# Transformer decoder layer with self-attention, cross-attention and feed-forward over sixteen blocks

A Trainium2 kernel in Tile, and a series of changes to it. Each change is traced through the code, then its result is given.

The tokens are cut into 16 items of 512, and each item has a causal job `a` and a cross job `x` of eight units, run in the sequence `order` with eight steps per job. Each step has an even half, with `row_max` and `max_rows`, and an odd half, with `weigh`, `exponential` and `values`; loads, norms, projections and stores are hung on half-steps by `at`, rank 0 ahead of rank 1. PE fills two PSUM pools of three two-bank tiles and two one-bank tiles, ACT takes exponentials and most evacuations, DVE takes reductions, caps and the other evacuations, Pool takes remainders and norm scalars, and SP takes nearly all DMAs. `tc.manual_schedule` names all five engines, so each works through its instructions in the order of the code. Tiles share slots by tag, and a first write waits until the last reader of the slot's previous tile is done.

## The inputs

The reference program's inputs, by name, type and shape:

~~~text
x: float32 [32, 256, 256]
ctx_1024: float32 [32, 256, 256]
mask_1x1xSxS2_ik0: int32 [1, 1, 256, 256]
L0_attn_Wqa: float32 [256, 64]
L0_attn_Wqb: float32 [64, 256]
L0_attn_Wkva: float32 [256, 32]
L0_attn_Wkvb: float32 [32, 128]
L0_attn_Wout: float32 [256, 256]
L0_attn_bout: float32 [256]
L0_xattn_wq: float32 [256, 256]
L0_xattn_bq: float32 [256]
L0_xattn_wk: float32 [256, 256]
L0_xattn_bk: float32 [256]
L0_xattn_wv: float32 [256, 256]
L0_xattn_bv: float32 [256]
L0_xattn_wo: float32 [256, 256]
L0_xattn_bo: float32 [256]
L0_ffn_w1: float32 [1024, 256]
L0_ffn_b1: float32 [1024]
L0_ffn_w2: float32 [256, 1024]
L0_ffn_b2: float32 [256]
~~~

## The kernel

This version passes the check below.

~~~python
from contextlib import ExitStack
import numpy as np
import concourse.bass as bass
import concourse.tile as tile
from concourse import mybir
from concourse.masks import make_identity
from concourse._compat import with_exitstack
F32 = mybir.dt.float32
F32R = mybir.dt.float32r
BF16 = mybir.dt.bfloat16
F16 = mybir.dt.float16
F8 = mybir.dt.float8e4
I32 = mybir.dt.int32
AF = mybir.ActivationFunctionType
ALU = mybir.AluOpType
AX = mybir.AxisListType
PSUM = bass.MemoryType.PSUM
B, S, E = 32, 256, 256
H, KVH, D = 16, 4, 16
QL, KVL, FF = 64, 32, 1024
P = 128
G = 4
HB = 32
TOK = 2 * S
NI = B * S // TOK
NT = TOK // P
EC = E // P
FC = FF // P
SCALE = D ** -0.5
NEG_CAUSAL = -1.0e30
NEG_MASK = -float(2 ** 32)
HIGHEST = 3.0e38
NO_CAP = float(2 ** 100)
EPS = 1e-5
@with_exitstack
def decoder_layer(
    ctx: ExitStack,
    tc: tile.TileContext,
    x, ctxT, mask,
    w_a, w_q, w_k, w_v, w_out, b_out,
    x_wq, x_bq, x_wk, x_bk, x_wv, x_bv, x_wo, x_bo,
    f_w1, f_b1, f_w2, f_b2,
    cossin, ones2, low, sel,
    out,
):
    nc = tc.nc
    const = ctx.enter_context(tc.tile_pool(name="const", bufs=1))
    act = ctx.enter_context(tc.tile_pool(name="act", bufs=2))
    sm = ctx.enter_context(tc.tile_pool(name="sm", bufs=2))
    p_sc = ctx.enter_context(tc.tile_pool(name="p_sc", bufs=3, space=PSUM))
    p_mm = ctx.enter_context(tc.tile_pool(name="p_mm", bufs=2, space=PSUM))
    def mm_bank(name):
        return p_mm.tile([P, 512], F32, tag="mm", name=name)
    def two_banks(name):
        return p_sc.tile([P, 2, 512], F32, tag="sc", name=name)
    def fetch(t, src):
        nc.sync.dma_start(out=t, in_=src)
        return t
    def load(name, src):
        return fetch(const.tile(list(src.shape), src.dtype, name=name), src)
    def load_x(i):
        xt = act.tile([P, NT, E], F32, tag="x", name=f"x_{i}", bufs=5)
        return fetch(xt, x[i * TOK : (i + 1) * TOK, :].rearrange("(t p) e -> p t e", p=P))
    def load_ctx(i):
        ct = act.tile([P, EC, TOK], F32, tag="ctxT", name=f"ctxT_{i}", bufs=1)
        return fetch(ct, ctxT[:, i * TOK : (i + 1) * TOK].rearrange("(c p) t -> p c t", p=P))
    half = const.tile([P, NT], F32, name="half")
    nc.vector.memset(half, -0.5)
    ident = const.tile([P, P], F32, name="ident")
    make_identity(nc, ident)
    ident_r = const.tile([P, P], F32R, name="ident_r")
    nc.vector.tensor_copy(ident_r, ident)
    mask_t = act.tile([P, 2, 2, S], F32, tag="x", name="mask_t", bufs=5)
    first = load_x(0)
    wa_sb = load("wa_sb", w_a)
    bout_sb = load("bout_sb", b_out)
    wk_f = fetch(sm.tile([P, 2, E], F32, tag="hl", name="wk_f", bufs=3), w_k)
    wq_f = fetch(sm.tile([P, 2, E], F32, tag="hl", name="wq_f", bufs=3), w_q)
    cs_sb = load("cs_sb", cossin)
    wv_f = fetch(sm.tile([P, KVH * D], F32, tag="ms", name="wv_f"), w_v)
    low_sb = load("low_sb", low)
    ones2_f = fetch(sm.tile([P, P], F32, tag="nmT", name="ones2_f"), ones2)
    sel_f = fetch(act.tile([4 * H, 4, P], F32, tag="oT", name="sel_f"), sel)
    wk_s = const.tile([P, 2, E], F32R, name="wk_s")
    wq_s = [const.tile([P, 2, E], F32R, name=f"wq_{h}") for h in "hl"]
    wv_s = const.tile([P, KVH * D], F32R, name="wv_s")
    ones2_sb = const.tile([P, P], F32R, name="ones2_sb")
    sel_sb = const.tile([4 * H, 4, P], F32R, name="sel_sb")
    causal_qk = const.tile([P, S], BF16, name="causal_qk")
    mb_qk = const.tile([P, 2, S], BF16, name="mb_qk")
    cap_kq = const.tile([P, 2, S], BF16, name="cap_kq")
    keep = const.tile([P, S], BF16, name="keep")
    w2_q = const.tile([P, FC, E], F8, name="w2_q")
    b2_q = const.tile([P, E], F16, name="b2_q")
    def latent_weights():
        nc.scalar.copy(wq_s[0], wq_f)
        nc.gpsimd.tensor_tensor(wq_s[1], wq_f, wq_s[0].bitcast(F32), ALU.subtract)
        for w, f in ((wk_s, wk_f), (wv_s, wv_f)):
            hi = sm.tile(list(f.shape), F32R, tag="t", name="hi_w")
            nc.scalar.copy(hi, f)
            nc.vector.scalar_tensor_tensor(w, hi.bitcast(F32), low_sb, f, ALU.mult, ALU.add)
    def score_constants():
        nc.vector.tensor_copy(ones2_sb, ones2_f)
        nc.gpsimd.tensor_copy(sel_sb, sel_f)
        tri_f = sm.tile([P, S], F32, tag="t", name="tri_f")
        nc.gpsimd.memset(tri_f, 0.0)
        nc.gpsimd.affine_select(
            out=tri_f, in_=tri_f, compare_op=ALU.is_ge, fill=NEG_CAUSAL,
            base=P, pattern=[[-1, S]], channel_multiplier=1,
        )
        nc.vector.tensor_copy(causal_qk, tri_f)
    def striped(name, shape, n, column):
        tiles = []
        for i in range(n):
            t = const.tile(shape, F32, name=f"{name}_{i}")
            nc.gpsimd.memset(t, 0.0)
            if column is not None:
                nc.gpsimd.memset(t[:, :, :, column : column + 1], 1.0)
            tiles.append(t)
        return tiles
    maxima = [t.bitcast(F32R) for t in striped("maxima", [P, 2, 4, HB], 2, None)]
    v_self = striped("v_self", [P, NT, KVH, HB], 1, 1)[0]
    v_cross = striped("v_cross", [P, NT, H, HB], 1, 1)[0]
    mask_sb = mask_t[:, 0].bitcast(I32)
    w2_f = [
        act.tile([P, FC // 2, E], F32, tag=tag, name=f"w2_f{h}", bufs=1)
        for h, tag in enumerate(("hq", "xnF"))
    ]
    b2_f = sm.tile([P, E], F32, tag="y16", name="b2_f", bufs=1)
    later = {}
    for name, src in (
        ("xwk", x_wk), ("xbk", x_bk), ("xwv", x_wv), ("xbv", x_bv), ("wout", w_out),
        ("xwq", x_wq), ("xbq", x_bq), ("xwo", x_wo), ("xbo", x_bo), ("w1", f_w1), ("b1", f_b1),
    ):
        later[name] = (const.tile(list(src.shape), src.dtype, name=f"{name}_sb"), src)
    xwk_sb, xbk_sb, xwv_sb, xbv_sb, wout_sb, xwq_sb, xbq_sb, xwo_sb, xbo_sb, w1_sb, b1_sb = (
        t for t, _ in later.values()
    )
    def fetch_later(*names):
        for n in names:
            fetch(*later[n])
    def fetch_mask():
        fetch(mask_sb, mask.rearrange("(c p) k -> p c k", p=P))
    def fetch_w2(h):
        fetch(w2_f[h], f_w2[:, h * FC // 2 : (h + 1) * FC // 2, :])
        if h == 1:
            fetch(b2_f, f_b2)
    def cross_mask():
        masked = mask_t[:, 1]
        nc.vector.tensor_scalar(masked, mask_sb, 0.0, None, ALU.is_equal)
        allm = const.tile([P, 2], F32, name="allm")
        nc.vector.tensor_reduce(allm, masked, AX.X, ALU.min)
        keep_c = const.tile([P, 2], F32, name="keep_c")
        nc.vector.tensor_scalar(keep_c, allm, -1.0, 1.0, ALU.mult, ALU.add)
        keep_t = act.tile([P, 3, P], F32, tag="oT", name="keep_t")
        nc.vector.memset(keep_t[:, 2], 1.0)
        for c in range(2):
            nc.vector.tensor_scalar(
                masked[:, c, :], masked[:, c, :], keep_c[:, c : c + 1], NEG_MASK,
                ALU.mult, ALU.mult,
            )
            nc.vector.tensor_scalar(
                keep_t[:, c], keep_t[:, 2], keep_c[:, c : c + 1], None, ALU.mult
            )
        nc.vector.tensor_copy(mb_qk, masked)
        return masked, keep_t
    def cross_mask_rows(masked):
        ps = mm_bank("ps_mb")
        for kc in range(2):
            for qc in range(2):
                nc.tensor.transpose(
                    ps[:, kc * S + qc * P : kc * S + (qc + 1) * P],
                    masked[:, qc, kc * P : (kc + 1) * P], ident,
                )
        nc.vector.tensor_scalar(
            cap_kq.rearrange("p c q -> p (c q)"), ps, NO_CAP / -NEG_MASK, NO_CAP, ALU.mult, ALU.add
        )
    def kept_rows(keep_t):
        ps = mm_bank("ps_keep")
        for c in range(2):
            nc.tensor.matmul(
                ps[:, c * P : (c + 1) * P], keep_t[:, c], ident, start=True, stop=True
            )
        nc.vector.tensor_copy(keep, ps[:, :S])
    def values_bias():
        rows = act.tile([P, 3, P], F32, tag="oT", name="bias_rows")
        nc.vector.memset(rows[:, 2], 1.0)
        ps = mm_bank("ps_bias")
        for c in range(EC):
            nc.vector.tensor_scalar(rows[:, c], rows[:, 2], xbv_sb[:, c : c + 1], None, ALU.mult)
            nc.tensor.matmul(
                ps[:, :E], rows[:, c], xwo_sb[:, c, :], start=(c == 0), stop=(c == EC - 1)
            )
        nc.vector.tensor_tensor(xbo_sb, ps[:, :E], xbo_sb, ALU.add)
    def quantized(h):
        nc.vector.tensor_copy(
            w2_q[:, h * FC // 2 : (h + 1) * FC // 2, :], w2_f[h], saturate=False
        )
        if h == 1:
            nc.vector.tensor_copy(b2_q, b2_f)
    class Norm:
        def __init__(self, xin, name):
            self.x, self.name = xin, name
            self.stats = sm.tile([P, NT, 6], F32, tag="stats", name=f"stats_{name}")
            self.mv = sm.tile([P, NT, 2], F32, tag="mv", name=f"mv_{name}")
            self.ve = sm.tile([P, NT], F32, tag="ve", name=f"ve_{name}")
            self.rstd = sm.tile([P, NT], F32, tag="rstd", name=f"rstd_{name}")
            self.shift = sm.tile([P, NT], F32, tag="shift", name=f"shift_{name}")
            self.xn = act.tile([P, NT, E], F32, tag="xn", name=f"xn_{name}", bufs=1)
        def moments(self, t2):
            two = slice(2 * t2, 2 * t2 + 2)
            for t in range(2 * t2, 2 * t2 + 2):
                nc.vector.bn_stats(self.stats[:, t, :], self.x[:, t, :])
                nc.vector.bn_aggr(self.mv[:, t, :], self.stats[:, t, :])
            nc.gpsimd.tensor_scalar(self.ve[:, two], self.mv[:, two, 1], EPS, None, ALU.add)
            nc.gpsimd.tensor_tensor(self.rstd[:, two], self.ve[:, two], half[:, two], ALU.pow)
            nc.gpsimd.tensor_scalar(self.ve[:, two], self.mv[:, two, 0], -1.0, None, ALU.mult)
            nc.gpsimd.tensor_tensor(self.shift[:, two], self.ve[:, two], self.rstd[:, two], ALU.mult)
        def scaled(self, t2, row):
            two = slice(2 * t2, 2 * t2 + 2)
            for t in range(2 * t2, 2 * t2 + 2):
                nc.scalar.activation(
                    self.xn[:, t, :], self.x[:, t, :], AF.Identity,
                    bias=self.shift[:, t : t + 1], scale=self.rstd[:, t : t + 1],
                )
            if row is not None:
                nc.gpsimd.tensor_tensor(
                    self.x[:, two, :], self.x[:, two, :],
                    row.unsqueeze(1).to_broadcast([P, 2, E]), ALU.add,
                )
    def transposed(xn, xnT, c, name):
        ps = mm_bank(f"ps_T_{name}_{c}")
        for t in range(NT):
            nc.tensor.transpose(ps[:, t * P : (t + 1) * P], xn[:, t, c * P : (c + 1) * P], ident)
        nc.scalar.copy(xnT[:, c, :], ps)
    def spread(job, t, part, e):
        queue = nc.scalar if job.first and e == 1 else nc.sync
        queue.dma_start(out=t, in_=part[e * 64 : (e + 1) * 64])
    def queries(job, c, hl):
        for e in range(2):
            g = 2 * c + e
            t = act.tile([P, TOK], F32R, tag=f"q{g}{job.set}", name=f"q{g}_{job.name}", bufs=1)
            rows = t.bitcast(F32).rearrange("(r s) t -> s r t", s=2)
            for s in range(2):
                spread(job, rows[s], hl[:, s, :].bitcast(F32), e)
            job.q[g] = t
    def keys(job, c, hl):
        for e in range(2):
            g = 2 * c + e
            t = act.tile([P, 2, TOK], F32R, tag=f"k{g}{job.set}", name=f"k{g}_{job.name}", bufs=1)
            rows = t.bitcast(F32).rearrange("(r s) h t -> s r h t", s=2)
            for s in range(2):
                spread(job, rows[s], hl.bitcast(F32), e)
            job.k[g] = [t[:, h, :] for h in range(2)]
    def halves(name):
        return sm.tile([P, 2, TOK], F32R, tag="hl", name=f"hl_{name}", bufs=3)
    def split(name, r, n=P):
        hl = halves(name)
        nc.scalar.copy(hl[:n, 0, :], r[:n])
        nc.gpsimd.tensor_tensor(hl[:n, 1, :], r[:n], hl[:n, 0, :].bitcast(F32), ALU.subtract)
        return hl
    def rope(name, parts, a, b, r):
        ps = mm_bank(f"ps_r_{name}")
        for m in range(2):
            for n, w in enumerate(parts):
                nc.tensor.matmul(
                    ps[:, m * S : (m + 1) * S], w[:, m, :], a[:, b * S : (b + 1) * S],
                    start=(n == 0), stop=(n == len(parts) - 1),
                )
        t = sm.tile([P, 2, S], F32, tag="t", name=f"t_{name}")
        nc.vector.tensor_tensor(t, ps.rearrange("p (m s) -> p m s", m=2), cs_sb, ALU.mult)
        nc.gpsimd.tensor_tensor(r[:, b * S : (b + 1) * S], t[:, 0, :], t[:, 1, :], ALU.add)
    def dense_pair(ps, t2, lhs, w, chunks):
        for t in range(2):
            for c in range(chunks):
                o = (2 * t2 + t) * P
                nc.tensor.matmul(
                    ps[:, t * E : (t + 1) * E], lhs[:, c, o : o + P], w[:, c, :],
                    start=(c == 0), stop=(c == chunks - 1),
                )
    class Job:
        def __init__(self, name, n, causal):
            self.name, self.set, self.causal, self.first = name, n % 2, causal, n == 0
            self.q, self.k = {}, {}
            self.num = {}
            self.mx, self.nmT, self.wT = {}, {}, {}
    units = [(g, b) for g in range(G) for b in range(2)]
    turn = [0]
    def row_max(job, u):
        g, b = units[u]
        mx = maxima[turn[0] % len(maxima)]
        turn[0] += 1
        pts = [two_banks(f"s1_{job.name}_{u}_{hp}") for hp in range(2)]
        for c in range(2):
            w = (c + 1) * P if job.causal else S
            for n, k_ in enumerate(job.k[g]):
                for j in range(4):
                    r = j * HB
                    nc.tensor.matmul(
                        pts[j // 2][:, j % 2, c * S : c * S + w],
                        job.q[g][r : r + HB, b * S + c * P : b * S + (c + 1) * P],
                        k_[r : r + HB, b * S : b * S + w],
                        start=(c == 0 and n == 0), stop=(c == 1 and n == 1),
                    )
        m = sm.tile([P, 2, 4], F32, tag="m", name=f"m_{job.name}_{u}")
        for j in range(4):
            for c in range(2):
                w = (c + 1) * P if job.causal else S
                ms = sm.tile([P, S], F32, tag="ms", name=f"ms_{job.name}_{u}_{j}_{c}")
                nc.vector.tensor_tensor_reduce(
                    ms[:, :w], pts[j // 2][:, j % 2, c * S : c * S + w],
                    causal_qk[:, S - w :] if job.causal else mb_qk[:, c, :],
                    -1.0, HIGHEST, ALU.add, ALU.min, m[:, c, j : j + 1],
                )
        nc.gpsimd.tensor_copy(mx[:, :, :, 0], m)
        nc.gpsimd.tensor_tensor(
            mx[:, :, :, 1], m, mx.bitcast(F32)[:, :, :, 0], ALU.subtract
        )
        job.mx[u] = mx
    def max_rows(job, u):
        mx = job.mx.pop(u)
        ps = mm_bank(f"ps_max_{job.name}_{u}")
        for c in range(2):
            nc.tensor.matmul(
                ps[:, c * P : (c + 1) * P], mx[:, c].rearrange("p j r -> p (j r)"), ident_r,
                start=True, stop=True,
            )
        nmT = sm.tile([P, S], F32R, tag="nmT", name=f"nmT_{job.name}_{u}")
        nc.scalar.copy(nmT, ps[:, :S])
        job.nmT[u] = nmT
    waiting = []
    def catch_up():
        cap = cap_kq.rearrange("p c q -> p (c q)").unsqueeze(1).to_broadcast([P, 2, 2 * S])
        while waiting:
            wT = waiting.pop(0)
            nc.vector.tensor_tensor(wT, wT, cap, ALU.min)
    def weigh(job, u):
        g, b = units[u]
        nmT = job.nmT.pop(u)
        pts = [two_banks(f"s2_{job.name}_{u}_{hp}") for hp in range(2)]
        for c in range(2):
            q0 = c * P if job.causal else 0
            kc = slice(b * S + c * P, b * S + (c + 1) * P)
            for n in range(3):
                for j in range(4):
                    r = j * HB
                    nc.tensor.matmul(
                        pts[j // 2][:, j % 2, c * S : c * S + S - q0],
                        job.k[g][n][r : r + HB, kc] if n < 2 else ones2_sb[r : r + HB, :],
                        job.q[g][r : r + HB, b * S + q0 : (b + 1) * S]
                        if n < 2 else nmT[r : r + HB, q0:S],
                        start=(c == 0 and n == 0), stop=(c == 1 and n == 2),
                    )
        job.wT[u] = pts
    def exponential(job, u, hp):
        n = S + P if job.causal else 2 * S
        for pt in [job.wT[u][hp]]:
            wT = sm.tile([P, 2, 2 * S], F32, tag=f"wT{hp}", name=f"wT_{job.name}_{u}_{hp}", bufs=3)
            nc.scalar.activation(wT[:, :, :n], pt[:, :, :n], AF.Exp, scale=SCALE)
            if job.causal:
                for jj in range(2):
                    o = wT[:, jj, :].rearrange("p (c x) -> p c x", c=4)[:, ::2, :]
                    nc.gpsimd.affine_select(
                        out=o, in_=o, compare_op=ALU.is_ge, fill=0.0, base=0,
                        pattern=[[0, 2], [1, P]], channel_multiplier=-1,
                    )
            else:
                waiting.append(wT)
            job.wT[u][hp] = wT
    def values(job, u):
        g, b = units[u]
        av = mm_bank(f"av_{job.name}_{u}")
        wTs = job.wT.pop(u)
        for c in range(2):
            q0 = c * P if job.causal else 0
            for j in range(4):
                head = g if job.causal else 4 * g + j
                nc.tensor.matmul(
                    av[j * HB : (j + 1) * HB, q0:S],
                    job.v[:, 2 * b + c, head, :],
                    wTs[j // 2][:, j % 2, c * S : c * S + S - q0],
                    start=(c == 0), stop=(c == 1),
                )
        if b == 0:
            job.num[g] = sm.tile([P, TOK], F32, tag="num", name=f"num_{job.name}_{g}")
        nc.scalar.copy(job.num[g][:, b * S : (b + 1) * S], av[:, :S])
        if b == 1:
            gather(job, g, job.num.pop(g))
    def gather(job, g, num):
        if g == 0:
            job.oT = act.tile([P, EC, TOK], F32, tag="oT", name=f"oT_{job.name}")
            job.den = sm.tile([2 * H, S], F32, tag="den", name=f"den_{job.name}", bufs=1)
        for b in range(2):
            nc.sync.dma_start(
                out=job.den[b * H + 4 * g : b * H + 4 * g + 4, :],
                in_=num[1::HB, b * S : (b + 1) * S],
            )
        nc.sync.dma_start(
            out=job.oT[g % 2 * 64 : g % 2 * 64 + 64, g // 2, :],
            in_=num.rearrange("(r s) t -> s r t", s=2)[0],
        )
    def invert(job):
        job.rec_f = sm.tile([2 * H, S], F32, tag="rec", name=f"rec_{job.name}", bufs=1)
        nc.vector.reciprocal(job.rec_f, job.den)
    def rounded(job):
        job.rec = sm.tile([4 * H, S], F32R, tag="rechl", name=f"rechl_{job.name}", bufs=1)
        hi = job.rec[: 2 * H]
        nc.scalar.copy(hi, job.rec_f)
        nc.gpsimd.tensor_tensor(job.rec[2 * H :], job.rec_f, hi.bitcast(F32), ALU.subtract)
    def divide(job, c):
        ps = mm_bank(f"ps_d_{job.name}_{c}")
        for b in range(2):
            nc.tensor.matmul(
                ps[:, b * S : (b + 1) * S], sel_sb[:, 2 * c + b, :], job.rec,
                start=True, stop=True,
            )
        nc.vector.tensor_tensor(job.oT[:, c, :], ps, job.oT[:, c, :], ALU.mult)
    jobs, steps = [], []
    order = [("a", 0), ("a", 1)]
    for i in range(NI - 2):
        order += [("x", i), ("a", i + 2)]
    order += [("x", NI - 2), ("x", NI - 1)]
    where = {}
    for n, (kind, i) in enumerate(order):
        job = Job(f"{kind}{i}", n, kind == "a")
        where[kind, i] = (8 * n, job)
        steps += [(job, u) for u in range(8)]
    places = {}
    def at(pos, fn, rank=0):
        places.setdefault(round(2 * pos), []).append((rank, fn))
    def entries(i):
        s0, ja = where["a", i]
        c0, jx = where["x", i]
        st = {}
        tight = i in (0, NI - 1)
        def load():
            st["x"] = first if i == 0 else load_x(i)
        def ln(name, t2, pos, pos2):
            def moments():
                if t2 == 0:
                    st["norm"] = Norm(st["x"], f"{name}{i}")
                st["norm"].moments(t2)
            def scaled():
                st["norm"].scaled(t2, {"a": bout_sb, "x": xbo_sb, "f": None}[name])
            at(pos + (0 if name == "a" else 0.5), moments, 1)
            at(pos2, scaled, 1)
        def tr(name):
            def run():
                tag = "xnF" if name == "f" else "xnT"
                st["xnT"] = act.tile([P, EC, TOK], F32, tag=tag, name=f"xnT_{name}{i}", bufs=1)
                for c in range(EC):
                    transposed(st["norm"].xn, st["xnT"], c, f"{name}{i}")
            return run
        def lat():
            ps = mm_bank(f"ps_lat_{i}")
            for c in range(EC):
                nc.tensor.matmul(
                    ps[: QL + KVL, :], wa_sb[:, c, :], st["xnT"][:, c, :],
                    start=(c == 0), stop=(c == EC - 1),
                )
            n = QL + KVL
            r = sm.tile([P, TOK], F32, tag="r", name=f"rlat_{i}")
            nc.scalar.copy(r[:n], ps[:n])
            hl = split(f"lat_{i}", r, n).bitcast(F32)
            st["lq"] = sm.tile([P, TOK], F32R, tag="lq", name=f"lq_{i}", bufs=1)
            st["lk"] = sm.tile([P, TOK], F32R, tag="lk", name=f"lk_{i}", bufs=1)
            for s in range(4):
                nc.sync.dma_start(
                    out=st["lk"].bitcast(F32)[s * KVL : (s + 1) * KVL], in_=hl[QL:n, s % 2, :]
                )
            for s in range(2):
                nc.sync.dma_start(
                    out=st["lq"].bitcast(F32)[s * QL : (s + 1) * QL], in_=hl[:QL, s, :]
                )
        def rotated(kind, c, pos):
            def run():
                r = st[kind, c] = sm.tile([P, TOK], F32, tag="r", name=f"r{kind}_{i}_{c}")
                parts = [w[:, :, c * P : (c + 1) * P] for w in (wq_s if kind == "q" else [wk_s])]
                for b in range(2):
                    rope(f"{kind}{i}_{c}_{b}", parts, st["l" + kind], b, r)
            def behind():
                (keys if kind == "k" else queries)(ja, c, split(f"{kind}{i}_{c}", st[kind, c]))
            at(pos, run)
            at(pos + 0.5, behind, 1)
        def value():
            ja.v = v_self
            ps = mm_bank(f"ps_v_{i}")
            for t in range(NT):
                nc.tensor.matmul(
                    ps[:, t * KVH * D : (t + 1) * KVH * D],
                    st["lk"][:, t * P : (t + 1) * P], wv_s, start=True, stop=True,
                )
            nc.scalar.copy(
                ja.v[:, :, :, 0::2],
                ps[:, : NT * KVH * D].rearrange("p (t h d) -> p t h d", t=NT, h=KVH),
            )
        def out_proj(job, w, t2):
            def run():
                ps = mm_bank(f"ps_o_{job.name}_{t2}")
                dense_pair(ps, t2, job.oT, w, EC)
                y = st["x"][:, 2 * t2 : 2 * t2 + 2, :].rearrange("p t e -> p (t e)")
                nc.vector.tensor_tensor(y, ps, y, ALU.add)
            return run
        def ctx_in():
            st["ctx"] = load_ctx(i)
        def xkey(c, pos):
            def run():
                ps = mm_bank(f"ps_xk_{i}_{c}")
                for k in range(EC):
                    nc.tensor.matmul(
                        ps, xwk_sb[:, k, c * P : (c + 1) * P], st["ctx"][:, k, :],
                        start=(k == 0), stop=(k == EC - 1),
                    )
                r = st["xk", c] = sm.tile([P, TOK], F32, tag="r", name=f"rxk_{i}_{c}")
                nc.scalar.activation(r, ps, AF.Identity, bias=xbk_sb[:, c : c + 1])
            at(pos, run)
            at(pos + 0.5, lambda: keys(jx, c, split(f"xk{i}_{c}", st["xk", c])), 1)
        def xvalue(t2):
            def run():
                jx.v = v_cross
                ps = mm_bank(f"ps_xv_{i}_{t2}")
                dense_pair(ps, t2, st["ctx"], xwv_sb, EC)
                for t in range(2):
                    nc.scalar.copy(
                        jx.v[:, 2 * t2 + t, :, 0::2],
                        ps[:, t * E : (t + 1) * E].rearrange("p (h d) -> p h d", h=H),
                    )
            return run
        def xquery(c, pos):
            def run():
                ps = mm_bank(f"ps_xq_{i}_{c}")
                for k in range(EC):
                    nc.tensor.matmul(
                        ps, xwq_sb[:, k, c * P : (c + 1) * P], st["xnT"][:, k, :],
                        start=(k == 0), stop=(k == EC - 1),
                    )
                r = st["x", c] = sm.tile([P, TOK], F32, tag="r", name=f"rx_{i}_{c}")
                nc.scalar.activation(r, ps, AF.Identity, bias=xbq_sb[:, c : c + 1])
                rb = r.rearrange("p (b s) -> p b s", b=2)
                nc.gpsimd.tensor_tensor(
                    rb, rb, keep.unsqueeze(1).to_broadcast([P, 2, S]), ALU.mult
                )
            at(pos, run)
            at(pos + 0.5, lambda: queries(jx, c, split(f"xq{i}_{c}", st["x", c])), 1)
        def hidden(f):
            def run():
                if f == 0:
                    st["hq"] = act.tile([P, FC, TOK], F8, tag="hq", name=f"hq_{i}", bufs=1)
                ps = mm_bank(f"ps_h_{i}_{f}")
                for c in range(EC):
                    nc.tensor.matmul(
                        ps, w1_sb[:, c, f * P : (f + 1) * P], st["xnT"][:, c, :],
                        start=(c == 0), stop=(c == EC - 1),
                    )
                nc.scalar.activation(
                    st["hq"][:, f, :], ps, AF.Relu, bias=b1_sb[:, f : f + 1], saturate=False
                )
            return run
        def final(t2, pos):
            def run():
                ps = mm_bank(f"ps_y_{i}_{t2}")
                dense_pair(ps, t2, st["hq"], w2_q, FC)
                y16 = sm.tile([P, 2, E], F16, tag="y16", name=f"y16_{i}_{t2}", bufs=1)
                nc.vector.tensor_tensor(
                    y16, ps.rearrange("p (t e) -> p t e", t=2),
                    b2_q.unsqueeze(1).to_broadcast([P, 2, E]), ALU.add,
                )
                y = st["x"][:, 2 * t2 : 2 * t2 + 2, :]
                nc.gpsimd.tensor_tensor(y, y, y16, ALU.add)
            def store():
                o = i * TOK + 2 * t2 * P
                nc.sync.dma_start(
                    out=out[o : o + 2 * P, :].rearrange("(t p) e -> p t e", p=P),
                    in_=st["x"][:, 2 * t2 : 2 * t2 + 2, :],
                )
            at(pos, run)
            at(pos + 0.5, store, 1)
        if i == 0:
            p = dict(load=-16, m=(-14, -13.5), n=(-13, -12.5), tr=-12, lat=-11, k=(-9, 0.5), q=(-8, 1.5), v=2.5)
        elif i == 1:
            p = dict(load=-20, m=(-8, -7), n=(-7.5, -6.5), tr=-6, lat=-5, k=(-3.5, -1.5), q=(-2.5, -0.5), v=2.5)
        else:
            p = dict(load=-27, m=(-20, -18), n=(-16.5, -15.5), tr=-14, lat=-13, k=(-11.5, -6.5), q=(-10.5, -5.5), v=1)
        at(s0 + p["load"], load)
        for c in range(2):
            ln("a", c, s0 + p["m"][c], s0 + p["n"][c])
        at(s0 + p["tr"], tr("a"))
        at(s0 + p["lat"], lat)
        for c in range(EC):
            for kind in "kq":
                rotated(kind, c, s0 + p[kind][c])
        at(s0 + p["v"], value)
        if i in (0, NI - 1):
            p = dict(inv=11.5, div=12.5, o=(13, 13.5), n=(13.5, 14), tr=14.5, q=(-1, -0.5), k=(-5, -4), ctx=-8, v=(3.5, 4))
            if i == 0:
                p.update(ctx=-13, v=(-2, 0))
        else:
            p = dict(inv=12, div=14.5, o=(15.5, 16.5), n=(18.5, 18.5), tr=20, q=(-3, -1), k=(-8, 1), ctx=-13, v=(-2, 0))
            if i == NI - 2:
                p.update(k=(-8, -1.5), v=(-2, -0.5))
        p.update({
            NI - 2: dict(inv2=13, div2=14.5, o2=(15.5, 16.5), n2=(16.5, 17.5), tr2=18, h=[18.5 + f / 2 for f in range(FC)], y=(23.5, 24)),
            NI - 1: dict(inv2=12.5, div2=14, o2=(14.5, 15), n2=(15, 15.5), tr2=16.5, h=[17 + f / 2 for f in range(FC)], y=(21, 21.5)),
        }.get(i, dict(inv2=13, div2=14.5, o2=(15.5, 16.5), n2=(16.5, 17.5), tr2=18, h=(19, 19.5, 20, 20.5, 21, 21.5, 22, 23), y=(25.5, 26.5))))
        at(s0 + p["inv"], lambda: invert(ja), 1)
        at(s0 + p["inv"] + 0.5, lambda: rounded(ja), 1)
        at(c0 + p["ctx"], ctx_in)
        at(c0 + p["inv2"], lambda: invert(jx), 1)
        at(c0 + p["inv2"] + 0.5, lambda: rounded(jx), 1)
        for c in range(EC):
            at(s0 + p["div"], lambda c=c: divide(ja, c))
            at(s0 + p["o"][c], out_proj(ja, wout_sb, c))
            ln("x", c, s0 + p["o"][c], s0 + p["n"][c])
            xquery(c, c0 + p["q"][c])
            xkey(c, c0 + p["k"][c])
            at(c0 + p["v"][c], xvalue(c))
            at(c0 + p["div2"], lambda c=c: divide(jx, c))
            at(c0 + p["o2"][c], out_proj(jx, xwo_sb, c))
            ln("f", c, c0 + p["o2"][c], c0 + p["n2"][c])
            final(c, c0 + p["y"][c])
        at(s0 + p["tr"], tr("x"))
        at(c0 + p["tr2"], tr("f"))
        for f in range(FC):
            at(c0 + p["h"][f], hidden(f))
    for i in range(NI):
        entries(i)
    at(-11.5, latent_weights)
    at(-9.5, score_constants)
    at(-1, fetch_mask)
    at(0.5, lambda: fetch_later("xwk", "xbk", "xwv", "xbv"))
    at(2.5, lambda: fetch_later("wout", "xwq", "xbq", "xwo", "xbo"))
    for h in range(2):
        at(4 + h, lambda h=h: fetch_w2(h))
    at(6, lambda: fetch_later("w1", "b1"))
    found = []
    at(4, lambda: found.extend(cross_mask()))
    at(5, lambda: cross_mask_rows(found[0]))
    at(5.5, lambda: kept_rows(found[1]))
    at(6.5, values_bias)
    for h in range(2):
        at(7.5 + h, lambda h=h: quantized(h))
    ctx.enter_context(tc.manual_schedule(engines={mybir.EngineType.PE, mybir.EngineType.DVE, mybir.EngineType.Activation, mybir.EngineType.Pool, mybir.EngineType.SP}))
    n = len(steps)
    sums = {}
    for k, (job, u) in enumerate(steps):
        sums.setdefault(k + (3 if job.causal else 4), []).append((job, u))
    for p in range(min(places), max(places) + 1):
        s, b = p // 2, p % 2
        got = lambda lag: steps[s - lag] if s >= 0 and 0 <= s - lag < n else None
        if b == 0:
            if got(0):
                row_max(*got(0))
            if got(1):
                max_rows(*got(1))
        else:
            if got(2):
                weigh(*got(2))
                exponential(*got(2), 0)
            for unit in sums.get(s, []):
                values(*unit)
            if got(2):
                exponential(*got(2), 1)
        for rank in range(2):
            for r, fn in places.get(p, []):
                if r == rank:
                    fn()
            if b == 0 and rank == 0:
                catch_up()
def _column(b):
    return np.ascontiguousarray(b.reshape(-1, P).T)
def _chunks(w):
    return np.ascontiguousarray(w.reshape(-1, P, w.shape[1]).transpose(1, 0, 2))
def _swap(w):
    return w.reshape(w.shape[0], -1, 2)[:, :, ::-1].reshape(w.shape)
def _both(w):
    return np.ascontiguousarray(np.stack([w, _swap(w)], axis=1))
def _constants():
    inv = (np.float32(1.0) / np.float32(10000.0) ** (np.arange(0, D, 2, dtype=np.float32) / np.float32(D))).astype(np.float32)
    f = np.outer(np.arange(S, dtype=np.float32), inv).astype(np.float32)
    cs = np.zeros((P // D, D, 2, S), np.float32)
    c, s = np.cos(f).T, np.sin(f).T
    cs[:, 0::2, 0], cs[:, 1::2, 0] = c, c
    cs[:, 0::2, 1], cs[:, 1::2, 1] = -s, s
    sel = np.zeros((2, 2, 2, 8, 2, 2, 8, D), np.float32)
    for b in range(2):
        for c in range(2):
            for h in range(8):
                sel[:, b, c, h, c, b, h] = 1.0
    low = np.zeros((P, 1), np.float32)
    low[2 * KVL :] = -1.0
    ones2 = np.zeros((4, HB, P), np.float32)
    ones2[:, :2] = 1.0
    return {"cossin": cs.reshape(P, 2, S), "ones2": ones2.reshape(P, P), "low": low, "sel": sel.reshape(4 * H, 4, P)}
def _layout(a):
    wkvb = a["L0_attn_Wkvb"].reshape(KVL, KVH, D, 2)
    every = lambda b: np.ascontiguousarray(np.broadcast_to(b, (P, b.shape[0])))
    return {
        "x": a["x"].reshape(B * S, E),
        "ctxT": np.ascontiguousarray(a["ctx_1024"].reshape(B * S, E).T),
        "mask": a["mask_1x1xSxS2_ik0"].reshape(S, S),
        "w_a": _chunks(np.concatenate([a["L0_attn_Wqa"], a["L0_attn_Wkva"]], axis=1)),
        "w_q": np.tile(_both(a["L0_attn_Wqb"]), (2, 1, 1)),
        "w_k": np.tile(_both(np.repeat(wkvb[..., 0], H // KVH, axis=1).reshape(KVL, H * D)), (4, 1, 1)),
        "w_v": np.tile(wkvb[..., 1].reshape(KVL, KVH * D), (4, 1)),
        "w_out": _chunks(a["L0_attn_Wout"]),
        "b_out": every(a["L0_attn_bout"]),
        "x_wq": _chunks(a["L0_xattn_wq"].T),
        "x_bq": _column(a["L0_xattn_bq"]),
        "x_wk": _chunks(a["L0_xattn_wk"].T),
        "x_bk": _column(a["L0_xattn_bk"]),
        "x_wv": _chunks(a["L0_xattn_wv"].T),
        "x_bv": _column(a["L0_xattn_bv"]),
        "x_wo": _chunks(a["L0_xattn_wo"].T),
        "x_bo": every(a["L0_xattn_bo"]),
        "f_w1": _chunks(a["L0_ffn_w1"].T),
        "f_b1": np.ascontiguousarray(a["L0_ffn_b1"].reshape(FC, P).T),
        "f_w2": _chunks(a["L0_ffn_w2"].T),
        "f_b2": every(a["L0_ffn_b2"]),
        **_constants(),
    }
def kernel(**inputs):
    import concourse.bacc as _bacc
    from concourse.bass_utils import run_bass_kernel_spmd as _run
    arrays = _layout({k: np.asarray(v) for k, v in inputs.items()})
    nc = _bacc.Bacc("TRN2", target_bir_lowering=False, num_devices=1)
    feeds, args = {}, []
    for name, v in arrays.items():
        v = np.ascontiguousarray(v)
        feeds[f"in_{name}"] = v
        args.append(
            nc.dram_tensor(f"in_{name}", v.shape, mybir.dt.from_np(v.dtype), kind="ExternalInput").ap()
        )
    args.append(nc.dram_tensor("out_y", (B * S, E), F32, kind="ExternalOutput").ap())
    with tile.TileContext(nc) as tc:
        decoder_layer(tc, *args)
    r = _run(nc, [feeds], core_ids=[0])
    return r.results[0]["out_y"].reshape(B, S, E)
~~~

## The check

Each version is built for the chip and then run in the instruction-level simulator with its race detector on. The run must end, and the outputs must be finite and agree with the reference within bounds. A version can fail by a data race (a PSUM bank conflict among them), a semaphore race, a deadlock, NaN or inf, wrong values, a read of memory that it has not written, or a refusal by the build. The simulator fills memory that was never written with NaN and refuses most reads of bytes that still belong to an earlier tile. Tile gives a tile its slot at its first write; tiles of one tag take their slots in the order in which the code first writes them, while other ready work may be reordered; a deadlock over slots is found when the kernel is built.

## Change 1, to the kernel above

~~~diff
--- before.py
+++ after.py
@@ -62,7 +62,10 @@
         xt = act.tile([P, NT, E], F32, tag="x", name=f"x_{i}", bufs=5)
         return fetch(xt, x[i * TOK : (i + 1) * TOK, :].rearrange("(t p) e -> p t e", p=P))
     def load_ctx(i):
-        ct = act.tile([P, EC, TOK], F32, tag="ctxT", name=f"ctxT_{i}", bufs=1)
+        ct = act.tile(
+            [P, EC, TOK], F32, name=f"ctxT_{i}",
+            **(dict(tag="x", bufs=5) if i == NI - 1 else dict(tag="ctxT", bufs=1)),
+        )
         return fetch(ct, ctxT[:, i * TOK : (i + 1) * TOK].rearrange("(c p) t -> p c t", p=P))
     half = const.tile([P, NT], F32, name="half")
     nc.vector.memset(half, -0.5)
@@ -201,11 +204,11 @@
     class Norm:
         def __init__(self, xin, name):
             self.x, self.name = xin, name
-            self.stats = sm.tile([P, NT, 6], F32, tag="stats", name=f"stats_{name}")
-            self.mv = sm.tile([P, NT, 2], F32, tag="mv", name=f"mv_{name}")
-            self.ve = sm.tile([P, NT], F32, tag="ve", name=f"ve_{name}")
-            self.rstd = sm.tile([P, NT], F32, tag="rstd", name=f"rstd_{name}")
-            self.shift = sm.tile([P, NT], F32, tag="shift", name=f"shift_{name}")
+            self.stats = sm.tile([P, NT, 6], F32, tag="stats", name=f"stats_{name}", bufs=3)
+            self.mv = sm.tile([P, NT, 2], F32, tag="mv", name=f"mv_{name}", bufs=3)
+            self.ve = sm.tile([P, NT], F32, tag="ve", name=f"ve_{name}", bufs=3)
+            self.rstd = sm.tile([P, NT], F32, tag="rstd", name=f"rstd_{name}", bufs=3)
+            self.shift = sm.tile([P, NT], F32, tag="shift", name=f"shift_{name}", bufs=3)
             self.xn = act.tile([P, NT, E], F32, tag="xn", name=f"xn_{name}", bufs=1)
         def moments(self, t2):
             two = slice(2 * t2, 2 * t2 + 2)
@@ -415,11 +418,11 @@
                 start=True, stop=True,
             )
         nc.vector.tensor_tensor(job.oT[:, c, :], ps, job.oT[:, c, :], ALU.mult)
-    jobs, steps = [], []
-    order = [("a", 0), ("a", 1)]
-    for i in range(NI - 2):
-        order += [("x", i), ("a", i + 2)]
-    order += [("x", NI - 2), ("x", NI - 1)]
+    steps = []
+    order = [("a", 0), ("a", 1), ("a", 2), ("x", 0), ("x", 1)]
+    for i in range(3, NI - 1):
+        order += [("a", i), ("x", i - 1)]
+    order[-1:] = [("a", NI - 1), ("x", NI - 3), ("x", NI - 2), ("x", NI - 1)]
     where = {}
     for n, (kind, i) in enumerate(order):
         job = Job(f"{kind}{i}", n, kind == "a")
@@ -432,7 +435,6 @@
         s0, ja = where["a", i]
         c0, jx = where["x", i]
         st = {}
-        tight = i in (0, NI - 1)
         def load():
             st["x"] = first if i == 0 else load_x(i)
         def ln(name, t2, pos, pos2):
@@ -575,12 +577,15 @@
                 )
             at(pos, run)
             at(pos + 0.5, store, 1)
-        if i == 0:
-            p = dict(load=-16, m=(-14, -13.5), n=(-13, -12.5), tr=-12, lat=-11, k=(-9, 0.5), q=(-8, 1.5), v=2.5)
-        elif i == 1:
-            p = dict(load=-20, m=(-8, -7), n=(-7.5, -6.5), tr=-6, lat=-5, k=(-3.5, -1.5), q=(-2.5, -0.5), v=2.5)
-        else:
-            p = dict(load=-27, m=(-20, -18), n=(-16.5, -15.5), tr=-14, lat=-13, k=(-11.5, -6.5), q=(-10.5, -5.5), v=1)
+        p = dict(load=-27, m=(-20, -18), n=(-16.5, -15.5), tr=-14, lat=-13, k=(-11.5, -6.5), q=(-10.5, -5.5), v=1)
+        p.update({
+            0: dict(load=-16, m=(-14, -13.5), n=(-13, -12.5), tr=-12, lat=-11, k=(-9, 0.5), q=(-8, 1.5), v=2.5),
+            1: dict(load=-20, m=(-8, -7), n=(-7.5, -6.5), tr=-6, lat=-5, k=(-3.5, -1.5), q=(-2.5, -0.5), v=2.5),
+            2: dict(load=-19, m=(-11, -10), n=(-9.5, -8.5), tr=-8, lat=-7, k=(-5.5, -2.5), q=(-4.5, -1.5), v=2.5),
+            4: dict(n=(-15, -14.5)),
+            5: dict(load=-24),
+            NI - 1: dict(m=(-17, -15), n=(-13.5, -12.5), tr=-12, lat=-11, k=(-9.5, -5.5), q=(-8.5, -4.5), v=2.5),
+        }.get(i, {}))
         at(s0 + p["load"], load)
         for c in range(2):
             ln("a", c, s0 + p["m"][c], s0 + p["n"][c])
@@ -590,18 +595,17 @@
             for kind in "kq":
                 rotated(kind, c, s0 + p[kind][c])
         at(s0 + p["v"], value)
-        if i in (0, NI - 1):
-            p = dict(inv=11.5, div=12.5, o=(13, 13.5), n=(13.5, 14), tr=14.5, q=(-1, -0.5), k=(-5, -4), ctx=-8, v=(3.5, 4))
-            if i == 0:
-                p.update(ctx=-13, v=(-2, 0))
-        else:
-            p = dict(inv=12, div=14.5, o=(15.5, 16.5), n=(18.5, 18.5), tr=20, q=(-3, -1), k=(-8, 1), ctx=-13, v=(-2, 0))
-            if i == NI - 2:
-                p.update(k=(-8, -1.5), v=(-2, -0.5))
+        p = dict(inv=12, div=14.5, o=(15.5, 16.5), n=(18.5, 18.5), tr=20, q=(-3, -1), k=(-8, 1), ctx=-13, v=(-2, 0))
+        p.update(inv2=13, div2=14.5, o2=(15.5, 16.5), n2=(16.5, 17.5), tr2=18, h=(19, 19.5, 20, 20.5, 21, 21.5, 22, 23), y=(25.5, 26.5))
+        eight = lambda pos: [pos + f / 2 for f in range(FC)]
         p.update({
-            NI - 2: dict(inv2=13, div2=14.5, o2=(15.5, 16.5), n2=(16.5, 17.5), tr2=18, h=[18.5 + f / 2 for f in range(FC)], y=(23.5, 24)),
-            NI - 1: dict(inv2=12.5, div2=14, o2=(14.5, 15), n2=(15, 15.5), tr2=16.5, h=[17 + f / 2 for f in range(FC)], y=(21, 21.5)),
-        }.get(i, dict(inv2=13, div2=14.5, o2=(15.5, 16.5), n2=(16.5, 17.5), tr2=18, h=(19, 19.5, 20, 20.5, 21, 21.5, 22, 23), y=(25.5, 26.5))))
+            0: dict(ctx=-21, k=(-8, -4), v=(-3, -2), inv2=12, div2=13.5, o2=(14.5, 15), n2=(15.5, 16), tr2=16.5, h=eight(17.5), y=(22.5, 23.5)),
+            1: dict(ctx=-9, k=(-6, -4), v=(3.5, 4)),
+            2: dict(ctx=-11, inv=16, div=18.5, o=(19.5, 20.5), n=(26.5, 26.5), tr=28),
+            NI - 3: dict(k=(-8, -5), v=(-3, -2), inv2=12, div2=13.5, o2=(14.5, 15), n2=(15.5, 16), tr2=16.5, h=eight(17), y=(21.5, 22)),
+            NI - 2: dict(ctx=-9, k=(-7, -5), v=(3.5, 4), inv2=12, div2=13.5, o2=(14.5, 15), n2=(15.5, 16), tr2=16.5, h=eight(17), y=(22.5, 23)),
+            NI - 1: dict(ctx=-14, k=(-7, -5), v=(3.5, 4), inv2=12, div2=13.5, o2=(14, 14.5), n2=(14.5, 15), tr2=16, h=eight(17.5), y=(22, 22.5)),
+        }.get(i, {}))
         at(s0 + p["inv"], lambda: invert(ja), 1)
         at(s0 + p["inv"] + 0.5, lambda: rounded(ja), 1)
         at(c0 + p["ctx"], ctx_in)
~~~

This change reorders the attention jobs, retimes loads, norms and projections, puts the last context tile under tag `x`, and gives the norm statistics three slots. Two things are to be checked: whether every load into tag `x` follows, on the SP queue, the store that frees its slot, and whether the last reads of single-slot `den` and `lk` never depend on work queued behind their next writes.

Tag `x` has five slots, held from step 29 by `x_0` to `x_4`, so `x_5` needs the slot of `x_0`. Item 5 starts at 72, and `load=-24` loads it at step 48, rank 0. Item 0's second store stands at 24 + 23.5 + 0.5 = 48, rank 1, behind that load on SP. This is a fault, but SP stops sooner.

`den` has one slot. Job `a2` starts at 16, and `inv=16` puts its last read, the `reciprocal`, at step 32, rank 1. Job `x0` starts at 24; unit 1's `values` is at 25 + 4 = 29, and its `gather` writes the next `den` from SP. Later in that half, `queries` for `x1` queues its spreads behind. By the Trainium skill's DMA page the issuing sequencer does the waiting, so they are held.

At step 32 `row_max` of `x1` precedes the `reciprocal` on DVE. The `den` write waits for `reciprocal`, `reciprocal` for `row_max`, `row_max` for the queries, and the queries for the `den` write. `lk` is likewise inverted at 213 against 217, later still.

Verdict: it deadlocks.

Result: the version deadlocked.

~~~text
DeadlockException: Deadlock detected!
Tile den_x0_3519 (needed by I-3520, InstDMACopy from kernel.py::397) is waiting for a slot of tag 'den' of pool 'sm' (bufs=1); all of that tag's slots are held by den_a2_2525.
If the tiles on a line above must be live at the same time, raise bufs= for their tag or give some of them another tag.
  line 738, in kernel: with tile.TileContext(nc) as tc:
~~~

## Change 2, to the kernel above

~~~diff
--- before.py
+++ after.py
@@ -62,7 +62,10 @@
         xt = act.tile([P, NT, E], F32, tag="x", name=f"x_{i}", bufs=5)
         return fetch(xt, x[i * TOK : (i + 1) * TOK, :].rearrange("(t p) e -> p t e", p=P))
     def load_ctx(i):
-        ct = act.tile([P, EC, TOK], F32, tag="ctxT", name=f"ctxT_{i}", bufs=1)
+        ct = act.tile(
+            [P, EC, TOK], F32, name=f"ctxT_{i}",
+            **(dict(tag="x", bufs=5) if i == NI - 1 else dict(tag="ctxT", bufs=1)),
+        )
         return fetch(ct, ctxT[:, i * TOK : (i + 1) * TOK].rearrange("(c p) t -> p c t", p=P))
     half = const.tile([P, NT], F32, name="half")
     nc.vector.memset(half, -0.5)
@@ -201,11 +204,11 @@
     class Norm:
         def __init__(self, xin, name):
             self.x, self.name = xin, name
-            self.stats = sm.tile([P, NT, 6], F32, tag="stats", name=f"stats_{name}")
-            self.mv = sm.tile([P, NT, 2], F32, tag="mv", name=f"mv_{name}")
-            self.ve = sm.tile([P, NT], F32, tag="ve", name=f"ve_{name}")
-            self.rstd = sm.tile([P, NT], F32, tag="rstd", name=f"rstd_{name}")
-            self.shift = sm.tile([P, NT], F32, tag="shift", name=f"shift_{name}")
+            self.stats = sm.tile([P, NT, 6], F32, tag="stats", name=f"stats_{name}", bufs=3)
+            self.mv = sm.tile([P, NT, 2], F32, tag="mv", name=f"mv_{name}", bufs=3)
+            self.ve = sm.tile([P, NT], F32, tag="ve", name=f"ve_{name}", bufs=3)
+            self.rstd = sm.tile([P, NT], F32, tag="rstd", name=f"rstd_{name}", bufs=3)
+            self.shift = sm.tile([P, NT], F32, tag="shift", name=f"shift_{name}", bufs=3)
             self.xn = act.tile([P, NT, E], F32, tag="xn", name=f"xn_{name}", bufs=1)
         def moments(self, t2):
             two = slice(2 * t2, 2 * t2 + 2)
@@ -415,11 +418,11 @@
                 start=True, stop=True,
             )
         nc.vector.tensor_tensor(job.oT[:, c, :], ps, job.oT[:, c, :], ALU.mult)
-    jobs, steps = [], []
-    order = [("a", 0), ("a", 1)]
-    for i in range(NI - 2):
-        order += [("x", i), ("a", i + 2)]
-    order += [("x", NI - 2), ("x", NI - 1)]
+    steps = []
+    order = [("a", 0), ("a", 1), ("a", 2), ("x", 0), ("x", 1)]
+    for i in range(3, NI - 1):
+        order += [("a", i), ("x", i - 1)]
+    order[-1:] = [("a", NI - 1), ("x", NI - 3), ("x", NI - 2), ("x", NI - 1)]
     where = {}
     for n, (kind, i) in enumerate(order):
         job = Job(f"{kind}{i}", n, kind == "a")
@@ -432,7 +435,6 @@
         s0, ja = where["a", i]
         c0, jx = where["x", i]
         st = {}
-        tight = i in (0, NI - 1)
         def load():
             st["x"] = first if i == 0 else load_x(i)
         def ln(name, t2, pos, pos2):
@@ -575,12 +577,16 @@
                 )
             at(pos, run)
             at(pos + 0.5, store, 1)
-        if i == 0:
-            p = dict(load=-16, m=(-14, -13.5), n=(-13, -12.5), tr=-12, lat=-11, k=(-9, 0.5), q=(-8, 1.5), v=2.5)
-        elif i == 1:
-            p = dict(load=-20, m=(-8, -7), n=(-7.5, -6.5), tr=-6, lat=-5, k=(-3.5, -1.5), q=(-2.5, -0.5), v=2.5)
-        else:
-            p = dict(load=-27, m=(-20, -18), n=(-16.5, -15.5), tr=-14, lat=-13, k=(-11.5, -6.5), q=(-10.5, -5.5), v=1)
+        p = dict(load=-27, m=(-20, -18), n=(-16.5, -15.5), tr=-14, lat=-13, k=(-11.5, -6.5), q=(-10.5, -5.5), v=1)
+        p.update({
+            0: dict(load=-16, m=(-14, -13.5), n=(-13, -12.5), tr=-12, lat=-11, k=(-9, 0.5), q=(-8, 1.5), v=2.5),
+            1: dict(load=-20, m=(-8, -7), n=(-7.5, -6.5), tr=-6, lat=-5, k=(-3.5, -1.5), q=(-2.5, -0.5), v=2.5),
+            2: dict(load=-19, m=(-11, -10), n=(-9.5, -8.5), tr=-8, lat=-7, k=(-5.5, -2.5), q=(-4.5, -1.5), v=2.5),
+            4: dict(n=(-15, -14.5)),
+            5: dict(load=-23),
+            NI - 2: dict(v=-4),
+            NI - 1: dict(load=-20, m=(-17, -15), n=(-13.5, -12.5), tr=-12, lat=-11, k=(-9.5, -5.5), q=(-8.5, -4.5), v=2.5),
+        }.get(i, {}))
         at(s0 + p["load"], load)
         for c in range(2):
             ln("a", c, s0 + p["m"][c], s0 + p["n"][c])
@@ -590,18 +596,17 @@
             for kind in "kq":
                 rotated(kind, c, s0 + p[kind][c])
         at(s0 + p["v"], value)
-        if i in (0, NI - 1):
-            p = dict(inv=11.5, div=12.5, o=(13, 13.5), n=(13.5, 14), tr=14.5, q=(-1, -0.5), k=(-5, -4), ctx=-8, v=(3.5, 4))
-            if i == 0:
-                p.update(ctx=-13, v=(-2, 0))
-        else:
-            p = dict(inv=12, div=14.5, o=(15.5, 16.5), n=(18.5, 18.5), tr=20, q=(-3, -1), k=(-8, 1), ctx=-13, v=(-2, 0))
-            if i == NI - 2:
-                p.update(k=(-8, -1.5), v=(-2, -0.5))
+        p = dict(inv=12, div=14.5, o=(15.5, 16.5), n=(18.5, 18.5), tr=20, q=(-3, -1), k=(-8, 1), ctx=-13, v=(-2, 0))
+        p.update(inv2=13, div2=14.5, o2=(15.5, 16.5), n2=(16.5, 17.5), tr2=18, h=(19, 19.5, 20, 20.5, 21, 21.5, 22, 23), y=(25.5, 26.5))
+        eight = lambda pos: [pos + f / 2 for f in range(FC)]
         p.update({
-            NI - 2: dict(inv2=13, div2=14.5, o2=(15.5, 16.5), n2=(16.5, 17.5), tr2=18, h=[18.5 + f / 2 for f in range(FC)], y=(23.5, 24)),
-            NI - 1: dict(inv2=12.5, div2=14, o2=(14.5, 15), n2=(15, 15.5), tr2=16.5, h=[17 + f / 2 for f in range(FC)], y=(21, 21.5)),
-        }.get(i, dict(inv2=13, div2=14.5, o2=(15.5, 16.5), n2=(16.5, 17.5), tr2=18, h=(19, 19.5, 20, 20.5, 21, 21.5, 22, 23), y=(25.5, 26.5))))
+            0: dict(ctx=-21, k=(-8, -4), v=(-3, -2), inv2=12, div2=13.5, o2=(14.5, 15), n2=(15.5, 16), tr2=16.5, h=eight(17.5), y=(22.5, 23.5)),
+            1: dict(ctx=-9, k=(-6, -4), v=(3.5, 4)),
+            2: dict(ctx=-11, div=18.5, o=(19.5, 20.5), n=(26.5, 26.5), tr=28),
+            NI - 3: dict(k=(-8, -5), v=(-3, -2), inv2=12, div2=13.5, o2=(14.5, 15), n2=(15.5, 16), tr2=16.5, h=eight(17), y=(21.5, 22)),
+            NI - 2: dict(ctx=-9, k=(-7, -5), v=(3.5, 4), inv2=12, div2=13.5, o2=(14.5, 15), n2=(15.5, 16), tr2=16.5, h=eight(17), y=(22.5, 23)),
+            NI - 1: dict(ctx=-14, k=(-7, -5), v=(3.5, 4), inv2=12, div2=13.5, o2=(14, 14.5), n2=(14.5, 15), tr2=16, h=eight(17.5), y=(22, 22.5)),
+        }.get(i, {}))
         at(s0 + p["inv"], lambda: invert(ja), 1)
         at(s0 + p["inv"] + 0.5, lambda: rounded(ja), 1)
         at(c0 + p["ctx"], ctx_in)
~~~

This change reorders the attention jobs, retimes loads, norms, values and projections, puts the last context tile under tag `x`, and gives the norm statistics three slots. Two things are to be checked: whether every write into tag `x` follows, on the SP queue, the store that frees its slot, and whether each `value` reads its single-slot `lk` without waiting on work that needs the next `lk`.

Tag `x` has five slots. `x_0`, `x_1`, `x_2`, `mask_t` and `x_3` fill them by step 13, and `x_4` at 29 takes that of `mask_t`, last read by `cross_mask_rows` at 5. `x_5` loads at 72 - 23 = 49, after item 0's last store at 48; `x_6` loads at 61, after 59. For i = 7 to 14 the load is at 16i - 35 and the last store of item i - 5 at 16i - 37. `x_15` loads at 204 after 203, and `ctxT_15` at 234 after 219. Every write stands behind its store on SP.

`value` against the next `lk` write is 2.5 against 3 for item 0, 18.5 against 27 for item 2, 16i - 7 against 16i - 5 for i = 3 to 13, and 212 against 213 for item 14. Item 1 alone is inverted, 10.5 against 9. There PE's attention units of steps 9 and 10 read `q` and `k` spread by step 8, and at 10.5 `entries(1)` appended `value` ahead of the `rotated` of `entries(2)`. So `lk` is released.

Verdict: it passes the check.

Result: the version passed the check.

## Change 3, on top of change 2

~~~diff
--- before.py
+++ after.py
@@ -204,11 +204,11 @@
     class Norm:
         def __init__(self, xin, name):
             self.x, self.name = xin, name
-            self.stats = sm.tile([P, NT, 6], F32, tag="stats", name=f"stats_{name}", bufs=3)
-            self.mv = sm.tile([P, NT, 2], F32, tag="mv", name=f"mv_{name}", bufs=3)
-            self.ve = sm.tile([P, NT], F32, tag="ve", name=f"ve_{name}", bufs=3)
-            self.rstd = sm.tile([P, NT], F32, tag="rstd", name=f"rstd_{name}", bufs=3)
-            self.shift = sm.tile([P, NT], F32, tag="shift", name=f"shift_{name}", bufs=3)
+            self.stats = sm.tile([P, NT, 6], F32, tag="stats", name=f"stats_{name}")
+            self.mv = sm.tile([P, NT, 2], F32, tag="mv", name=f"mv_{name}")
+            self.ve = sm.tile([P, NT], F32, tag="ve", name=f"ve_{name}")
+            self.rstd = sm.tile([P, NT], F32, tag="rstd", name=f"rstd_{name}")
+            self.shift = sm.tile([P, NT], F32, tag="shift", name=f"shift_{name}")
             self.xn = act.tile([P, NT, E], F32, tag="xn", name=f"xn_{name}", bufs=1)
         def moments(self, t2):
             two = slice(2 * t2, 2 * t2 + 2)
~~~

This change returns the norm tiles `stats`, `mv`, `ve`, `rstd` and `shift` from three slots each to the pool's two. Two things are to be checked: whether at most two norms hold `rstd` and `shift` between `moments` and `scaled` wherever the new job order overlaps them, and whether the ACT order of `scaled` calls, sharing one `xn` slot, never waits on a Pool write needing a later `scaled`.

Norm `x2` belongs to item 2, start 16: `moments` at 36 and 37, `scaled` twice at 42.5. Norm `a4`, start 56, has `moments` at 36 and 38, `scaled` at 41 and 41.5. Norm `f0`, cross start 24, has `moments` at 39 and 39.5, `scaled` at 39.5 and 40. At step 39 three norms need `rstd` and `shift`, and each tag has two slots. The tiles `stats`, `mv` and `ve` of the first two were last read by 38, so `f0` gets those; its `ALU.pow` write into `rstd` is the first without a slot, and Pool stops there.

The single `xn` slot passes from `f0` to `a4` to `x2`, emptied by `tr` at 40.5, 42 and 44, so ACT takes `scaled` in that order. The Trainium skill's PSUM page calls the ScalarE queue strict FIFO. The earliest release of an `rstd` slot is `scaled` of `a4` at 41.5. Ahead of it on ACT is `scaled` of `f0` at 39.5, which reads the `rstd` that Pool cannot write. Pool waits for ACT and ACT for Pool.

Verdict: it deadlocks.

Result: the version deadlocked.

~~~text
DeadlockException: Deadlock detected!
Tile rstd_f0_4555 (needed by I-4563, InstTensorTensor from kernel.py::219) is waiting for a slot of tag 'rstd' of pool 'sm' (bufs=2); all of that tag's slots are held by rstd_a4_4235, rstd_x2_4221.
Tile av_x1_4_4698 (needed by I-4699, InstMatmult from kernel.py::381) is waiting for a slot of tag 'mm' of pool 'p_mm' (bufs=2); all of that tag's slots are held by ps_max_x1_7_4656, ps_xk_2_0_4661.
If the tiles on a line above must be live at the same time, raise bufs= for their tag or give some of them another tag.
  line 739, in kernel: with tile.TileContext(nc) as tc:
~~~

## Change 4, to the kernel above

~~~diff
--- before.py
+++ after.py
@@ -329,11 +329,12 @@
         nc.scalar.copy(nmT, ps[:, :S])
         job.nmT[u] = nmT
     waiting = []
+    def capped(wT):
+        cap = cap_kq.rearrange("p c q -> p (c q)").unsqueeze(1).to_broadcast([P, 2, 2 * S])
+        nc.vector.tensor_tensor(wT, wT, cap, ALU.min)
     def catch_up():
-        cap = cap_kq.rearrange("p c q -> p (c q)").unsqueeze(1).to_broadcast([P, 2, 2 * S])
         while waiting:
-            wT = waiting.pop(0)
-            nc.vector.tensor_tensor(wT, wT, cap, ALU.min)
+            capped(waiting.pop(0))
     def weigh(job, u):
         g, b = units[u]
         nmT = job.nmT.pop(u)
@@ -355,7 +356,7 @@
     def exponential(job, u, hp):
         n = S + P if job.causal else 2 * S
         for pt in [job.wT[u][hp]]:
-            wT = sm.tile([P, 2, 2 * S], F32, tag=f"wT{hp}", name=f"wT_{job.name}_{u}_{hp}", bufs=3)
+            wT = sm.tile([P, 2, 2 * S], F32, tag=f"wT{hp}", name=f"wT_{job.name}_{u}_{hp}")
             nc.scalar.activation(wT[:, :, :n], pt[:, :, :n], AF.Exp, scale=SCALE)
             if job.causal:
                 for jj in range(2):
@@ -364,6 +365,8 @@
                         out=o, in_=o, compare_op=ALU.is_ge, fill=0.0, base=0,
                         pattern=[[0, 2], [1, P]], channel_multiplier=-1,
                     )
+            elif hp == 0:
+                capped(wT)
             else:
                 waiting.append(wT)
             job.wT[u][hp] = wT
@@ -382,7 +385,7 @@
                     start=(c == 0), stop=(c == 1),
                 )
         if b == 0:
-            job.num[g] = sm.tile([P, TOK], F32, tag="num", name=f"num_{job.name}_{g}")
+            job.num[g] = sm.tile([P, TOK], F32, tag="num", name=f"num_{job.name}_{g}", bufs=3)
         nc.scalar.copy(job.num[g][:, b * S : (b + 1) * S], av[:, :S])
         if b == 1:
             gather(job, g, job.num.pop(g))
~~~

This change cuts each `wT` tag from three slots to two, caps the first cross-attention half inside `exponential`, and gives `num` three slots. Two things are to be checked: whether `exponential` for half 0 can wait for the later-traced `values` that frees its `wT0` slot without those `values` depending on it, and whether both halves are capped by `cap_kq` before `values` reads them.

Unit k's `exponential` is in step k + 2, half 0 ahead of that step's `values` and half 1 behind them. When half 0 starts, the two `wT0` slots hold units k - 2 and k - 1. If unit k - 2 is causal, its `values` came at k + 1. If it is cross, its `values` comes at k + 2, so ACT waits for later-traced PE work. On PE only `weigh` of unit k stands ahead of it in that half: it needs `nmT`, copied at k + 1, and `sc` tiles released by `exponential` of k - 1 and by the `row_max` reductions of the even half. The `mm` bank for `av` was evacuated by calls traced before. None of these needs the waiting Exp, so PE reaches `values` and frees the slot.

Half 0 goes to `capped` right after its Exp, at k + 2. Half 1 enters `waiting`, and `catch_up` caps it in the even half of k + 3. Cross `values` reads both at k + 4. `cap_kq` is written at step 5, and the first cross Exp is at 18, so both halves are capped before they are read.

Verdict: it passes the check.

Result: the version passed the check.
